# A change to a kernel

A Trainium2 kernel in raw Bass. Each change is traced through the code before it is run; then its result is given, and at the end why.

## The inputs

From the reference program:

~~~python
kernel_name = 'mk_adj_seq_d2_adj_r2_7f30c1'
~~~

The reference program's inputs, by name, type and shape:

~~~text
x: float32 [32, 256, 256]
adj: int32 [32, 256, 256]
L0_gnn_Wq: float32 [256, 256]
L0_gnn_Wk: float32 [256, 256]
L0_gnn_Wv: float32 [256, 256]
L0_gnn_Wo: float32 [256, 256]
L0_gnn_bo: float32 [256]
L0_gnn_gamma: float32 [256]
L0_gnn_beta: float32 [256]
L1_gnn_W: float32 [512, 256]
L1_gnn_b: float32 [256]
L1_gnn_gamma: float32 [256]
L1_gnn_beta: float32 [256]
~~~

## The kernel

This version passes the check below.

~~~python
from contextlib import ExitStack
import concourse.bass as bass
from concourse import mybir
F32 = mybir.dt.float32
F32R = mybir.dt.float32r
BF16 = mybir.dt.bfloat16
I32 = mybir.dt.int32
ALU = mybir.AluOpType
ACT = mybir.ActivationFunctionType
P = 128
MASKED = -(2.0 ** 100)
LN_EPS = 1e-5
DEGREE_EPS = 1e-13
def gnn_kernel(nc: bass.Bass, x, adj, Wq, Wk, Wv, Wo, bo, gamma0, beta0, W1, b1, gamma1, beta1, out):
    G, N, D = x.shape
    T = N // P
    C = D // P
    J = 2
    SCALE = float(D) ** -0.5
    ROOT = float(D) ** -0.5
    assert T == 2 and C == 2 and N == D == 256 and W1.shape[0] == J * D
    FIRST, LAST = -1, G + 2
    LOOP_FIRST = 5
    LOOP_PAIRS = (G - 3 - LOOP_FIRST) // 2
    LOOP_END = LOOP_FIRST + 2 * LOOP_PAIRS
    with ExitStack() as ctx:
        def sb(name, shape, dt=F32):
            return ctx.enter_context(nc.sbuf_tensor(name, shape, dt))
        def sem(name):
            return ctx.enter_context(nc.semaphore(name))
        def split_pair(name, shape):
            return sb(name + "_hi", shape, F32R), sb(name + "_lo", shape, F32R)
        ident = sb("ident", [P, P])
        ident_b = sb("ident_b", [P, P], BF16)
        ones_b = sb("ones_b", [P, 1], BF16)
        minus_half, eps_c = (sb(n, [P, 2 * T]) for n in ("minus_half", "eps_c"))
        wq_s, wk_s, wv_s, wo_s = (sb(n, [P, C, D]) for n in ("wq_s", "wk_s", "wv_s", "wo_s"))
        wqT, wkT, wvT = (sb(n, [P, C, D]) for n in ("wqT", "wkT", "wvT"))
        w1_s = sb("w1_s", [P, J * C, D])
        wqk_hi, wqk_lo = split_pair("wqk", [P, C, D])
        wvo_hi, wvo_lo = split_pair("wvo", [P, C, D])
        w1_hi, w1_lo = split_pair("w1", [P, J * C, D])
        bo_r, gamma0_r, beta0_r, gamma1_r, beta1_r = (
            sb(n, [P, T, D]) for n in ("bo_r", "gamma0_r", "beta0_r", "gamma1_r", "beta1_r"))
        b1_r = sb("b1_r", [P, D])
        x_s = sb("x_s", [P, 2, T, D])
        adj_s = sb("adj_s", [P, 2, T, N], I32)
        kind = sb("kind", [P, T, N], BF16)
        no_edge = sb("no_edge", [P, 2, T, N], BF16)
        maskT = sb("maskT", [P, 2, T, J, N], F32R)
        x_bo = sb("x_bo", [P, 2, T, D])
        xT_hi, xT_lo = split_pair("xT", [P, C, N])
        qT_hi, qT_lo = split_pair("qT", [P, C, N])
        v_hi, v_lo = split_pair("v", [P, T, D])
        neg_score = sb("neg_score", [P, T, N])
        neg_max = sb("neg_max", [P, T])
        prob = sb("prob", [P, T, N])
        prob_sum = sb("prob_sum", [P, 2, T])
        inv_sum = sb("inv_sum", [P, T])
        pT_hi, pT_lo = split_pair("pT", [P, T, N])
        y0 = sb("y0", [P, T, D])
        h = sb("h", [P, 2, T, D])
        h_hi, h_lo = split_pair("h", [P, T, D])
        nb_hi, nb_lo = split_pair("nb", [P, C, J * N])
        degree = sb("degree", [P, T * J])
        inv_degree = sb("inv_degree", [P, 2, T * J])
        z_a = sb("z_a", [P, T, D])
        z_b = sb("z_b", [P, T, D])
        y1 = sb("y1", [P, 2, T, D])
        square = sb("square", [P, 2 * T, D])
        ln_sum = sb("ln_sum", [P, 2, 2 * T])
        neg_mean = sb("neg_mean", [P, 2, 2 * T])
        scaled_mean = sb("scaled_mean", [P, 2, 2 * T])
        var = sb("var", [P, 2, 2 * T])
        var_eps = sb("var_eps", [P, 2 * T])
        rstd = sb("rstd", [P, 2, 2 * T])
        shift = sb("shift", [P, 2, 2 * T])
        bank = [ctx.enter_context(nc.psum_tensor(f"bank{i}", [P, 512], F32)) for i in range(8)]
        BQ, BV, BS, BZ0, BZ1, BN0, BN1, BO0 = bank
        q_ps = pT_ps = BQ
        v_ps = xT_ps = BV
        s_ps = BS
        deg_ps = BS[:, 0:T * J]
        z_ps = [BZ0, BZ1]
        o_ps = [BO0, BZ0]
        kindT_ps = BO0[:, :].bitcast(BF16)[:, 0:T * N]
        nb_ps = [BN0, BN1]
        qk_in, vo_in, w1_in, vectors_in = (sem(n) for n in ("qk_in", "vo_in", "w1_in", "vectors_in"))
        x_in = [sem("x_in0"), sem("x_in1")]
        adj_in = [sem("adj_in0"), sem("adj_in1")]
        stored = [sem("stored0"), sem("stored1")]
        zeros_set, ident_set, const_set = sem("zeros_set"), sem("ident_set"), sem("const_set")
        wT_made, wT_out, w_made, w_hi_set, w_ready = (
            sem(n) for n in ("wT_made", "wT_out", "w_made", "w_hi_set", "w_ready"))
        xT_made, kindT_made, q_made, v_made, s_made, z_made, pT_made, o_made, nb_made, deg_made = (
            sem(n) for n in ("xT_made", "kindT_made", "q_made", "v_made", "s_made", "z_made",
                             "pT_made", "o_made", "nb_made", "deg_made"))
        q_hi_set, v_hi_set, xT_hi_set, pT_hi_set, nb_hi_set, h_hi_set = (
            sem(n) for n in ("q_hi_set", "v_hi_set", "xT_hi_set", "pT_hi_set", "nb_hi_set", "h_hi_set"))
        prob_set = sem("prob_set")
        squares_set = [sem("squares0_set"), sem("squares1_set")]
        norm_set = [sem("norm0_set"), sem("norm1_set")]
        kind_set, no_edge_set, masks_set, q_lo_set, v_lo_set, xT_lo_set, pT_lo_set, nb_lo_set = (
            sem(n) for n in ("kind_set", "no_edge_set", "masks_set", "q_lo_set", "v_lo_set",
                             "xT_lo_set", "pT_lo_set", "nb_lo_set"))
        mean_set = [sem("mean0_set"), sem("mean1_set")]
        neg_mean_set = [sem("neg_mean0_set"), sem("neg_mean1_set")]
        scored, inv_sum_set, degree_set, inv_degree_set, z_a_set, z_b_set, y0_set, y1_set = (
            sem(n) for n in ("scored", "inv_sum_set", "degree_set", "inv_degree_set", "z_a_set",
                             "z_b_set", "y0_set", "y1_set"))
        x_bo_set, scaled0, h_set, h_lo_set, scaled1, out_set = (
            sem(n) for n in ("x_bo_set", "scaled0", "h_set", "h_lo_set", "scaled1", "out_set"))
        var_set = [sem("var0_set"), sem("var1_set")]
        rstd_set = [sem("rstd0_set"), sem("rstd1_set")]
        shift_set = [sem("shift0_set"), sem("shift1_set")]
        def there(c):
            return 0 <= c < G
        def wait(eng, s, value):
            if not isinstance(value, int) or value > 0:
                eng.wait_ge(s, value)
        def steps(eng, step):
            for c in range(FIRST, LOOP_FIRST):
                step(0, c)
            with eng.Fori(0, LOOP_PAIRS) as pair:
                for b in range(2):
                    step(2 * pair, LOOP_FIRST + b)
            for c in range(LOOP_END, LAST + 1):
                step(0, c)
        def dma_count(p, c):
            return 8 * p + 16 * (c // 2 + 1)
        VECTORS_IN = 16 * (5 * T + 1)
        block = ctx.enter_context(nc.Block())
        @block.sync
        def _(sp):
            def load(p, c):
                sp.dma_start(x_s[:, c % 2, :, :], x[p + c].rearrange("(t p) d -> p t d", p=P))\
                  .then_inc(x_in[c % 2], 16)
            def load_adj(p, c):
                sp.dma_start(adj_s[:, c % 2, :, :], adj[p + c].rearrange("(t p) m -> p t m", p=P))\
                  .then_inc(adj_in[c % 2], 16)
            for w, s in ((Wq, wq_s), (Wk, wk_s)):
                sp.dma_start(s[:, :, :], w.rearrange("(c p) e -> p c e", p=P)).then_inc(qk_in, 16)
            load(0, 0)
            load_adj(0, 0)
            load(0, 1)
            load_adj(0, 1)
            def step(p, c):
                if there(c + 3):
                    wait(sp, xT_made, p + c + 2)
                    wait(sp, x_bo_set, p + c + 2)
                    load(p, c + 3)
                    wait(sp, kind_set, p + c + 2)
                    load_adj(p, c + 3)
                if there(c - 3):
                    wait(sp, out_set, p + c - 2)
                    sp.dma_start(out[p + c - 3].rearrange("(t p) d -> p t d", p=P),
                                 y1[:, (c - 3) % 2, :, :]).then_inc(stored[(c - 3) % 2], 16)
            steps(sp, step)
            for s in stored:
                sp.wait_ge(s, 16 * (G // 2))
        @block.tensor
        def _(pe):
            def product(dst, lhs, rhs, first, last):
                (a_hi, a_lo), (b_hi, b_lo) = lhs, rhs
                pe.matmul(dst, a_lo, b_hi, start=first, stop=False)
                pe.matmul(dst, a_hi, b_lo, start=False, stop=False)
                return pe.matmul(dst, a_hi, b_hi, start=False, stop=last)
            pe.wait_ge(ident_set, 1)
            for n, (w, ps) in enumerate(((wq_s, BQ), (wk_s, BV), (wv_s, BS))):
                pe.wait_ge(qk_in if n < 2 else vo_in, 32)
                for k in range(C):
                    for e in range(C):
                        mm = pe.transpose(ps[:, e * D + k * P:e * D + (k + 1) * P],
                                          w[:, k, e * P:(e + 1) * P], ident[:, :])
                mm.then_inc(wT_made, 1)
            for n, (lhs, rhs, ps) in enumerate(((wqT, wkT, BZ0), (wvT, wo_s, BZ1))):
                pe.wait_ge(wT_out, 2 + n)
                for k in range(C):
                    for e in range(C):
                        mm = pe.matmul(ps[:, k * D:(k + 1) * D], lhs[:, e, k * P:(k + 1) * P],
                                       rhs[:, e, :], start=(e == 0), stop=(e == C - 1))
                mm.then_inc(w_made, 1)
            def z_tile(p, c, t):
                for j in range(J):
                    for d in range(C):
                        cols = slice(j * N + t * P, j * N + (t + 1) * P)
                        mm = product(z_ps[t][:, j * D:(j + 1) * D],
                                     (nb_hi[:, d, cols], nb_lo[:, d, cols]),
                                     (w1_hi[:, j * C + d, :], w1_lo[:, j * C + d, :]),
                                     d == 0, d == C - 1)
                mm.then_inc(z_made, 1)
            def nb_chunk(p, c, d):
                wait(pe, nb_lo_set, C * (p + c - 1) + d + 1)
                for n, part in enumerate((h_lo, h_hi)):
                    for m in range(T):
                        mm = pe.matmul(nb_ps[d][:, :], part[:, m, d * P:(d + 1) * P],
                                       maskT[:, c % 2, m, :, :].rearrange("p j n -> p (j n)"),
                                       start=(n == 0 and m == 0), stop=(n == 1 and m == T - 1))
                mm.then_inc(nb_made, 1)
            def step(p, c):
                if there(c):
                    if c == 0:
                        pe.wait_ge(w_ready, 3)
                    wait(pe, xT_lo_set, p + c + 1)
                    for d in range(C):
                        for k in range(C):
                            cols = slice(d * P, (d + 1) * P)
                            mm = product(q_ps[:, d * N:(d + 1) * N],
                                         (wqk_hi[:, k, cols], wqk_lo[:, k, cols]),
                                         (xT_hi[:, k, :], xT_lo[:, k, :]), k == 0, k == C - 1)
                    mm.then_inc(q_made, 1)
                if there(c - 2):
                    nb_chunk(p, c - 2, 1)
                if there(c):
                    for t in range(T):
                        for k in range(C):
                            rows = slice(t * P, (t + 1) * P)
                            mm = product(v_ps[:, t * D:(t + 1) * D],
                                         (xT_hi[:, k, rows], xT_lo[:, k, rows]),
                                         (wvo_hi[:, k, :], wvo_lo[:, k, :]), k == 0, k == C - 1)
                    mm.then_inc(v_made, 1)
                    wait(pe, q_lo_set, p + c + 1)
                    wait(pe, degree_set, p + c - 1)
                    for t in range(T):
                        for d in range(C):
                            rows = slice(t * P, (t + 1) * P)
                            mm = product(s_ps[:, t * N:(t + 1) * N],
                                         (qT_hi[:, d, rows], qT_lo[:, d, rows]),
                                         (xT_hi[:, d, :], xT_lo[:, d, :]), d == 0, d == C - 1)
                    mm.then_inc(s_made, 1)
                if there(c - 2):
                    wait(pe, nb_lo_set, C * (p + c - 1))
                    wait(pe, y0_set, T * min(c, G) if isinstance(p, int) else T * (p + c))
                    z_tile(p, c, 0)
                if there(c - 1):
                    wait(pe, masks_set, p + c)
                    wait(pe, scored, T * min(c + 1, G) if isinstance(p, int) else T * (p + c + 1))
                    for t in range(T):
                        for j in range(J):
                            for m in range(T):
                                mask_b = maskT[:, (c - 1) % 2, m, j, :].bitcast(BF16)[
                                    :, 2 * t * P + 1:2 * (t + 1) * P:2]
                                mm = pe.matmul(deg_ps[:, t * J + j:t * J + j + 1], mask_b, ones_b[:, :],
                                               start=(m == 0), stop=(m == T - 1))
                    mm.then_inc(deg_made, 1)
                if there(c):
                    wait(pe, prob_set, T * (p + c + 1))
                    for t in range(T):
                        for m in range(T):
                            mm = pe.transpose(pT_ps[:, m * N + t * P:m * N + (t + 1) * P],
                                              prob[:, t, m * P:(m + 1) * P], ident[:, :])
                    mm.then_inc(pT_made, 1)
                if there(c + 1):
                    wait(pe, x_in[(c + 1) % 2], dma_count(p, c + 1))
                    wait(pe, v_lo_set, p + c + 1)
                    if c == -1:
                        pe.wait_ge(wT_out, 3)
                    for t in range(T):
                        for k in range(C):
                            mm = pe.transpose(xT_ps[:, k * N + t * P:k * N + (t + 1) * P],
                                              x_s[:, (c + 1) % 2, t, k * P:(k + 1) * P], ident[:, :])
                    mm.then_inc(xT_made, 1)
                if there(c - 2):
                    wait(pe, z_b_set, T * (p + c - 2))
                    z_tile(p, c, 1)
                if there(c):
                    wait(pe, pT_lo_set, p + c + 1)
                    wait(pe, v_lo_set, p + c + 1)
                    wait(pe, masks_set, p + c + 1)
                    for t in range(T):
                        if t == 1:
                            wait(pe, z_b_set, T * (p + c - 2) + 1)
                            wait(pe, y0_set, T * (p + c))
                        for m in range(T):
                            rows = slice(t * P, (t + 1) * P)
                            mm = product(o_ps[t][:, 0:D], (pT_hi[:, m, rows], pT_lo[:, m, rows]),
                                         (v_hi[:, m, :], v_lo[:, m, :]), m == 0, m == T - 1)
                        mm.then_inc(o_made, 1)
                if there(c - 1):
                    wait(pe, h_hi_set, p + c)
                    wait(pe, h_lo_set, p + c)
                    nb_chunk(p, c - 1, 0)
                if there(c + 1):
                    wait(pe, kind_set, p + c + 2)
                    if c == -1:
                        pe.wait_ge(ident_set, 2)
                    wait(pe, y0_set, T * (p + c) + 1)
                    for t in range(T):
                        for m in range(T):
                            mm = pe.transpose(kindT_ps[:, m * N + t * P:m * N + (t + 1) * P],
                                              kind[:, t, m * P:(m + 1) * P], ident_b[:, :])
                    mm.then_inc(kindT_made, 1)
            steps(pe, step)
        @block.scalar
        def _(act):
            for w, s in ((Wv, wv_s), (Wo, wo_s)):
                act.dma_start(s[:, :, :], w.rearrange("(c p) e -> p c e", p=P)).then_inc(vo_in, 16)
            act.dma_start(w1_s[:, :, :], W1.rearrange("(c p) e -> p c e", p=P)).then_inc(w1_in, 16)
            for v, s in ((bo, bo_r), (gamma0, gamma0_r), (beta0, beta0_r), (gamma1, gamma1_r), (beta1, beta1_r)):
                for t in range(T):
                    act.dma_start(s[:, t, :], v.partition_broadcast(P)).then_inc(vectors_in, 16)
            act.dma_start(b1_r[:, :], b1.partition_broadcast(P)).then_inc(vectors_in, 16)
            act.wait_ge(w1_in, 16)
            act.activation(w1_hi[:, :, :], w1_s[:, :, :], ACT.Copy).then_inc(w_hi_set, 1)
            for n, (hi, ps) in enumerate(((wqk_hi, BZ0), (wvo_hi, BZ1))):
                act.wait_ge(w_made, n + 1)
                act.activation(hi[:, :, :].rearrange("p c n -> p (c n)"), ps[:, :], ACT.Copy)\
                   .then_inc(w_hi_set, 1)
            def flat(a):
                return a[:, :, :].rearrange("p c n -> p (c n)")
            def norm(layer, p, g, t):
                y = y0[:, t, :] if layer == 0 else y1[:, g % 2, t, :]
                col = T * layer + t
                wait(act, shift_set[layer], p + g + 1)
                act.activation(y, y, ACT.Identity, bias=shift[:, g % 2, col:col + 1],
                               scale=rstd[:, g % 2, col:col + 1]).then_inc(norm_set[layer], 1)
            def squares(layer, p, g):
                y = y0[:, :, :] if layer == 0 else y1[:, g % 2, :, :]
                wait(act, mean_set[layer], p + g + 1)
                for t in range(T):
                    col = T * layer + t
                    act.activation(square[:, col, :], y[:, t, :], ACT.Square, scale=ROOT,
                                   bias=scaled_mean[:, g % 2, col:col + 1],
                                   accum_out=var[:, g % 2, col:col + 1]).then_inc(squares_set[layer], 1)
            def step(p, c):
                if there(c - 1):
                    squares(0, p, c - 1)
                if there(c - 2):
                    wait(act, nb_made, C * (p + c - 2) + 1)
                    act.activation(nb_hi[:, 0, :], nb_ps[0][:, :], ACT.Copy).then_inc(nb_hi_set, 1)
                if there(c):
                    wait(act, q_made, p + c + 1)
                    act.activation(flat(qT_hi), q_ps[:, :], ACT.Copy).then_inc(q_hi_set, 1)
                if there(c - 2):
                    wait(act, nb_made, C * (p + c - 1))
                    act.activation(nb_hi[:, 1, :], nb_ps[1][:, :], ACT.Copy).then_inc(nb_hi_set, 1)
                if there(c - 1):
                    norm(0, p, c - 1, 0)
                if there(c):
                    wait(act, v_made, p + c + 1)
                    act.activation(flat(v_hi), v_ps[:, :], ACT.Copy).then_inc(v_hi_set, 1)
                if there(c - 1):
                    norm(0, p, c - 1, 1)
                if there(c - 3):
                    squares(1, p, c - 3)
                if there(c):
                    for t in range(T):
                        wait(act, scored, T * (p + c) + t + 1)
                        act.activation(prob[:, t, :], neg_score[:, t, :], ACT.Exp, scale=-1.0,
                                       bias=neg_max[:, t:t + 1],
                                       accum_out=prob_sum[:, c % 2, t:t + 1]).then_inc(prob_set, 1)
                    wait(act, pT_made, p + c + 1)
                    act.activation(flat(pT_hi), pT_ps[:, :], ACT.Copy).then_inc(pT_hi_set, 1)
                if there(c - 1):
                    wait(act, h_set, p + c)
                    wait(act, nb_made, C * (p + c - 1))
                    act.activation(flat(h_hi), h[:, (c - 1) % 2, :, :].rearrange("p t d -> p (t d)"),
                                   ACT.Copy).then_inc(h_hi_set, 1)
                if there(c + 1):
                    wait(act, xT_made, p + c + 2)
                    act.activation(flat(xT_hi), xT_ps[:, :], ACT.Copy).then_inc(xT_hi_set, 1)
                if there(c - 3):
                    for t in range(T):
                        norm(1, p, c - 3, t)
            steps(act, step)
        @block.vector
        def _(dve):
            def flat(a):
                return a[:, :, :].rearrange("p c n -> p (c n)")
            def low(lo, full, hi):
                return dve.tensor_tensor(lo, full, hi.bitcast(F32), ALU.subtract)
            for n, (wT, ps) in enumerate(((wqT, BQ), (wkT, BV), (wvT, BS))):
                dve.wait_ge(wT_made, n + 1)
                dve.tensor_copy(flat(wT), ps[:, :]).then_inc(wT_out, 1)
            dve.wait_ge(w_hi_set, 1)
            low(flat(w1_lo), flat(w1_s), flat(w1_hi)).then_inc(w_ready, 1)
            for n, (lo, hi, ps) in enumerate(((wqk_lo, wqk_hi, BZ0), (wvo_lo, wvo_hi, BZ1))):
                dve.wait_ge(w_hi_set, n + 2)
                low(flat(lo), ps[:, :], flat(hi)).then_inc(w_ready, 1)
            dve.wait_ge(vectors_in, VECTORS_IN)
            def mask(p, c, j):
                ins = dve.tensor_scalar(maskT[:, c % 2, :, j, :],
                                        kindT_ps.rearrange("p (m n) -> p m n", m=T),
                                        float(j + 1), None, ALU.is_equal)
                if j == J - 1:
                    ins.then_inc(masks_set, 1)
            def edge_kind(p, c):
                wait(dve, adj_in[c % 2], dma_count(p, c))
                wait(dve, kindT_made, p + c)
                wait(dve, no_edge_set, p + c)
                dve.tensor_scalar(kind[:, :, :], adj_s[:, c % 2, :, :], -1.0, 3.0, ALU.max, ALU.min)\
                   .then_inc(kind_set, 1)
            def edge_mask(p, c):
                wait(dve, kind_set, p + c + 1)
                dve.tensor_scalar(no_edge[:, c % 2, :, :], kind[:, :, :], 0.0, MASKED,
                                  ALU.is_equal, ALU.mult).then_inc(no_edge_set, 1)
            def z_first(p, c, t):
                wait(dve, z_made, T * (p + c) + t + 1)
                wait(dve, inv_degree_set, p + c + 1)
                dve.scalar_tensor_tensor(out=z_a[:, t, :], in0=z_ps[t][:, 0:D],
                                         scalar=inv_degree[:, c % 2, t * J:t * J + 1], in1=b1_r[:, :],
                                         op0=ALU.mult, op1=ALU.add).then_inc(z_a_set, 1)
            def z_second(p, c, t):
                wait(dve, z_a_set, T * (p + c) + t + 1)
                dve.scalar_tensor_tensor(out=z_b[:, t, :], in0=z_ps[t][:, D:2 * D],
                                         scalar=inv_degree[:, c % 2, t * J + 1:t * J + 2],
                                         in1=z_a[:, t, :], op0=ALU.mult, op1=ALU.add).then_inc(z_b_set, 1)
            def relu_residual(p, c, t):
                wait(dve, z_b_set, T * (p + c) + t + 1)
                wait(dve, stored[c % 2], dma_count(p, c - 2))
                dve.scalar_tensor_tensor(out=y1[:, c % 2, t, :], in0=z_b[:, t, :], scalar=0.0,
                                         in1=h[:, c % 2, t, :], op0=ALU.max, op1=ALU.add,
                                         accum_out=ln_sum[:, c % 2, T + t:T + t + 1]).then_inc(y1_set, 1)
            def attention_residual(p, c, t):
                wait(dve, o_made, T * (p + c) + t + 1)
                wait(dve, inv_sum_set, p + c + 1)
                wait(dve, x_bo_set, p + c + 1)
                wait(dve, h_set, p + c)
                dve.scalar_tensor_tensor(out=y0[:, t, :], in0=o_ps[t][:, 0:D], scalar=inv_sum[:, t:t + 1],
                                         in1=x_bo[:, c % 2, t, :], op0=ALU.mult, op1=ALU.add,
                                         accum_out=ln_sum[:, c % 2, t:t + 1]).then_inc(y0_set, 1)
            def means(layer, p, g):
                s = slice(T * layer, T * (layer + 1))
                wait(dve, (y0_set, y1_set)[layer], T * (p + g + 1))
                wait(dve, shift_set[layer], p + g - 1)
                dve.tensor_scalar(scaled_mean[:, g % 2, s], ln_sum[:, g % 2, s], -ROOT / D, None, ALU.mult)\
                   .then_inc(mean_set[layer], 1)
                dve.tensor_scalar(neg_mean[:, g % 2, s], ln_sum[:, g % 2, s], -1.0 / D, None, ALU.mult)\
                   .then_inc(neg_mean_set[layer], 1)
            def step(p, c):
                if there(c + 1):
                    edge_kind(p, c + 1)
                if there(c - 2):
                    wait(dve, nb_hi_set, C * (p + c - 2) + 1)
                    low(nb_lo[:, 0, :], nb_ps[0][:, :], nb_hi[:, 0, :]).then_inc(nb_lo_set, 1)
                if there(c):
                    wait(dve, q_hi_set, p + c + 1)
                    low(flat(qT_lo), q_ps[:, :], flat(qT_hi)).then_inc(q_lo_set, 1)
                if there(c - 2):
                    wait(dve, nb_hi_set, C * (p + c - 1))
                    low(nb_lo[:, 1, :], nb_ps[1][:, :], nb_hi[:, 1, :]).then_inc(nb_lo_set, 1)
                if there(c):
                    wait(dve, kindT_made, p + c + 1)
                    wait(dve, nb_made, C * (p + c - 1))
                    wait(dve, deg_made, p + c - 1)
                    mask(p, c, 0)
                    wait(dve, v_hi_set, p + c + 1)
                    low(flat(v_lo), v_ps[:, :], flat(v_hi)).then_inc(v_lo_set, 1)
                    dve.wait_ge(vectors_in, VECTORS_IN)
                    wait(dve, s_made, p + c + 1)
                    wait(dve, no_edge_set, p + c + 1)
                    for t in range(T):
                        dve.tensor_tensor_reduce(out=neg_score[:, t, :], in0=s_ps[:, t * N:(t + 1) * N],
                                                 in1=no_edge[:, c % 2, t, :], scale=-SCALE, scalar=3.0e38,
                                                 op0=ALU.add, op1=ALU.min,
                                                 accum_out=neg_max[:, t:t + 1]).then_inc(scored, 1)
                    mask(p, c, 1)
                if there(c - 2):
                    z_first(p, c - 2, 0)
                if there(c - 1):
                    wait(dve, deg_made, p + c)
                    dve.tensor_scalar(degree[:, :], deg_ps, DEGREE_EPS, None, ALU.add).then_inc(degree_set, 1)
                if there(c + 1):
                    edge_mask(p, c + 1)
                if there(c - 2):
                    z_second(p, c - 2, 0)
                if there(c - 1):
                    wait(dve, degree_set, p + c)
                    dve.reciprocal(inv_degree[:, (c - 1) % 2, :], degree[:, :]).then_inc(inv_degree_set, 1)
                if there(c - 2):
                    relu_residual(p, c - 2, 0)
                if there(c):
                    wait(dve, pT_hi_set, p + c + 1)
                    low(flat(pT_lo), pT_ps[:, :], flat(pT_hi)).then_inc(pT_lo_set, 1)
                    wait(dve, prob_set, T * (p + c + 1))
                    dve.reciprocal(inv_sum[:, :], prob_sum[:, c % 2, :]).then_inc(inv_sum_set, 1)
                if there(c + 1):
                    wait(dve, xT_hi_set, p + c + 2)
                    low(flat(xT_lo), xT_ps[:, :], flat(xT_hi)).then_inc(xT_lo_set, 1)
                if there(c - 2):
                    z_first(p, c - 2, 1)
                if there(c):
                    attention_residual(p, c, 0)
                if there(c - 2):
                    z_second(p, c - 2, 1)
                if there(c):
                    attention_residual(p, c, 1)
                if there(c - 2):
                    relu_residual(p, c - 2, 1)
                if there(c):
                    means(0, p, c)
                if there(c - 2):
                    means(1, p, c - 2)
            steps(dve, step)
        @block.gpsimd
        def _(pool):
            for n, m in enumerate((ident, ident_b)):
                pool.memset(m[:, :], 0.0).then_inc(zeros_set, 1)
                pool.wait_ge(zeros_set, n + 1)
                pool.affine_select(out=m[:, :], in_=m[:, :], compare_op=ALU.not_equal, fill=1.0, base=0,
                                   pattern=[[-1, P]], channel_multiplier=1).then_inc(ident_set, 1)
            pool.memset(ones_b[:, :], 1.0).then_inc(const_set, 1)
            for m, value in ((minus_half, -0.5), (eps_c, LN_EPS)):
                pool.memset(m[:, :], value).then_inc(const_set, 1)
            pool.wait_ge(const_set, 3)
            pool.wait_ge(vectors_in, VECTORS_IN)
            def statistics(layer, p, g):
                s = slice(T * layer, T * (layer + 1))
                wait(pool, squares_set[layer], T * (p + g + 1))
                pool.tensor_tensor(var_eps[:, s], var[:, g % 2, s], eps_c[:, s], ALU.add)\
                    .then_inc(var_set[layer], 1)
                wait(pool, var_set[layer], p + g + 1)
                pool.tensor_tensor(rstd[:, g % 2, s], var_eps[:, s], minus_half[:, s], ALU.pow)\
                    .then_inc(rstd_set[layer], 1)
                wait(pool, rstd_set[layer], p + g + 1)
                wait(pool, neg_mean_set[layer], p + g + 1)
                pool.tensor_tensor(shift[:, g % 2, s], neg_mean[:, g % 2, s], rstd[:, g % 2, s], ALU.mult)\
                    .then_inc(shift_set[layer], 1)
            def step(p, c):
                if there(c - 1):
                    statistics(0, p, c - 1)
                if there(c + 1):
                    g = (c + 1) % 2
                    wait(pool, x_in[g], dma_count(p, c + 1))
                    wait(pool, y0_set, T * (p + c))
                    pool.tensor_tensor(x_bo[:, g, :, :], x_s[:, g, :, :], bo_r[:, :, :], ALU.add)\
                        .then_inc(x_bo_set, 1)
                if there(c - 1):
                    g = (c - 1) % 2
                    wait(pool, norm_set[0], T * (p + c))
                    pool.tensor_tensor(y0[:, :, :], y0[:, :, :], gamma0_r[:, :, :], ALU.mult)\
                        .then_inc(scaled0, 1)
                    wait(pool, scaled0, p + c)
                    wait(pool, y1_set, T * (p + c - 2))
                    pool.tensor_tensor(h[:, g, :, :], y0[:, :, :], beta0_r[:, :, :], ALU.add)\
                        .then_inc(h_set, 1)
                if there(c - 3):
                    statistics(1, p, c - 3)
                if there(c - 1):
                    wait(pool, h_hi_set, p + c)
                    wait(pool, nb_made, C * (p + c - 1))
                    pool.tensor_tensor(h_lo[:, :, :], h[:, g, :, :], h_hi[:, :, :].bitcast(F32),
                                       ALU.subtract).then_inc(h_lo_set, 1)
                if there(c - 3):
                    y = y1[:, (c - 3) % 2, :, :]
                    wait(pool, norm_set[1], T * (p + c - 2))
                    pool.tensor_tensor(y, y, gamma1_r[:, :, :], ALU.mult).then_inc(scaled1, 1)
                    wait(pool, scaled1, p + c - 2)
                    pool.tensor_tensor(y, y, beta1_r[:, :, :], ALU.add).then_inc(out_set, 1)
            steps(pool, step)
_INS = ['x', 'adj', 'L0_gnn_Wq', 'L0_gnn_Wk', 'L0_gnn_Wv', 'L0_gnn_Wo', 'L0_gnn_bo', 'L0_gnn_gamma',
        'L0_gnn_beta', 'L1_gnn_W', 'L1_gnn_b', 'L1_gnn_gamma', 'L1_gnn_beta']
def kernel(**inputs):
    import numpy as _np
    import concourse.bacc as _bacc
    from concourse import mybir as _mybir
    from concourse.bass_utils import run_bass_kernel_spmd as _run
    nc = _bacc.Bacc("TRN2", target_bir_lowering=False, num_devices=1)
    arrays, args = {}, []
    for name in _INS:
        a = _np.ascontiguousarray(inputs[name])
        arrays[f"in_{name}_dram"] = a
        args.append(nc.dram_tensor(f"in_{name}_dram", a.shape, _mybir.dt.from_np(a.dtype),
                                   kind="ExternalInput").ap())
    args.append(nc.dram_tensor("out_dram", inputs["x"].shape, _mybir.dt.float32, kind="ExternalOutput").ap())
    gnn_kernel(nc, *args)
    r = _run(nc, [arrays], core_ids=[0])
    return r.results[0]["out_dram"]
~~~

## The check

Each version is built for the chip and then run in the instruction-level simulator with its race detector on. The run must end, and the outputs must be finite and agree with the reference within bounds. A version can fail by a data race, a semaphore race, a deadlock, NaN or inf, wrong values, a read of memory that it has not written, or a refusal by the build. The simulator fills memory that was never written with NaN and refuses most reads of bytes that still belong to an earlier tile.

## Change 1, to the kernel above

~~~diff
--- before.py
+++ after.py
@@ -118,8 +118,10 @@
         def wait(eng, s, value):
             if not isinstance(value, int) or value > 0:
                 eng.wait_ge(s, value)
-        def steps(eng, step):
-            for c in range(FIRST, LOOP_FIRST):
+        def steps(eng, step, after_first=lambda: None):
+            step(0, FIRST)
+            after_first()
+            for c in range(FIRST + 1, LOOP_FIRST):
                 step(0, c)
             with eng.Fori(0, LOOP_PAIRS) as pair:
                 for b in range(2):
@@ -160,38 +162,43 @@
                 sp.wait_ge(s, 16 * (G // 2))
         @block.tensor
         def _(pe):
-            def product(dst, lhs, rhs, first, last):
-                (a_hi, a_lo), (b_hi, b_lo) = lhs, rhs
-                pe.matmul(dst, a_lo, b_hi, start=first, stop=False)
-                pe.matmul(dst, a_hi, b_lo, start=False, stop=False)
-                return pe.matmul(dst, a_hi, b_hi, start=False, stop=last)
+            def product(dst, terms, lo_set, count):
+                for n, ((a_hi, _), (b_hi, b_lo)) in enumerate(terms):
+                    pe.matmul(dst, a_hi, b_lo, start=(n == 0), stop=False)
+                    pe.matmul(dst, a_hi, b_hi, start=False, stop=False)
+                wait(pe, lo_set, count)
+                for n, ((_, a_lo), (b_hi, _)) in enumerate(terms):
+                    mm = pe.matmul(dst, a_lo, b_hi, start=False, stop=(n == len(terms) - 1))
+                return mm
             pe.wait_ge(ident_set, 1)
-            for n, (w, ps) in enumerate(((wq_s, BQ), (wk_s, BV), (wv_s, BS))):
+            for n, (w, ps) in enumerate(((wq_s, BS), (wk_s, BN0), (wv_s, BN1))):
                 pe.wait_ge(qk_in if n < 2 else vo_in, 32)
                 for k in range(C):
                     for e in range(C):
                         mm = pe.transpose(ps[:, e * D + k * P:e * D + (k + 1) * P],
                                           w[:, k, e * P:(e + 1) * P], ident[:, :])
                 mm.then_inc(wT_made, 1)
-            for n, (lhs, rhs, ps) in enumerate(((wqT, wkT, BZ0), (wvT, wo_s, BZ1))):
-                pe.wait_ge(wT_out, 2 + n)
-                for k in range(C):
-                    for e in range(C):
-                        mm = pe.matmul(ps[:, k * D:(k + 1) * D], lhs[:, e, k * P:(k + 1) * P],
-                                       rhs[:, e, :], start=(e == 0), stop=(e == C - 1))
-                mm.then_inc(w_made, 1)
+            def weight_products():
+                for n, (lhs, rhs, ps) in enumerate(((wqT, wkT, BZ0), (wvT, wo_s, BZ1))):
+                    pe.wait_ge(wT_out, 2 + n)
+                    for k in range(C):
+                        for e in range(C):
+                            mm = pe.matmul(ps[:, k * D:(k + 1) * D], lhs[:, e, k * P:(k + 1) * P],
+                                           rhs[:, e, :], start=(e == 0), stop=(e == C - 1))
+                    mm.then_inc(w_made, 1)
             def z_tile(p, c, t):
                 for j in range(J):
-                    for d in range(C):
-                        cols = slice(j * N + t * P, j * N + (t + 1) * P)
-                        mm = product(z_ps[t][:, j * D:(j + 1) * D],
-                                     (nb_hi[:, d, cols], nb_lo[:, d, cols]),
-                                     (w1_hi[:, j * C + d, :], w1_lo[:, j * C + d, :]),
-                                     d == 0, d == C - 1)
+                    cols = slice(j * N + t * P, j * N + (t + 1) * P)
+                    mm = product(z_ps[t][:, j * D:(j + 1) * D],
+                                 [((nb_hi[:, d, cols], nb_lo[:, d, cols]),
+                                   (w1_hi[:, j * C + d, :], w1_lo[:, j * C + d, :])) for d in range(C)],
+                                 nb_lo_set, C * (p + c - 1))
                 mm.then_inc(z_made, 1)
             def nb_chunk(p, c, d):
                 wait(pe, nb_lo_set, C * (p + c - 1) + d + 1)
-                for n, part in enumerate((h_lo, h_hi)):
+                for n, part in enumerate((h_hi, h_lo)):
+                    if d == 0:
+                        wait(pe, (h_hi_set, h_lo_set)[n], p + c + 1)
                     for m in range(T):
                         mm = pe.matmul(nb_ps[d][:, :], part[:, m, d * P:(d + 1) * P],
                                        maskT[:, c % 2, m, :, :].rearrange("p j n -> p (j n)"),
@@ -200,36 +207,39 @@
             def step(p, c):
                 if there(c):
                     if c == 0:
-                        pe.wait_ge(w_ready, 3)
+                        pe.wait_ge(w_ready, 1)
                     wait(pe, xT_lo_set, p + c + 1)
                     for d in range(C):
-                        for k in range(C):
-                            cols = slice(d * P, (d + 1) * P)
-                            mm = product(q_ps[:, d * N:(d + 1) * N],
-                                         (wqk_hi[:, k, cols], wqk_lo[:, k, cols]),
-                                         (xT_hi[:, k, :], xT_lo[:, k, :]), k == 0, k == C - 1)
+                        cols = slice(d * P, (d + 1) * P)
+                        mm = product(q_ps[:, d * N:(d + 1) * N],
+                                     [((wqk_hi[:, k, cols], wqk_lo[:, k, cols]),
+                                       (xT_hi[:, k, :], xT_lo[:, k, :])) for k in range(C)], w_ready, 1)
                     mm.then_inc(q_made, 1)
                 if there(c - 2):
                     nb_chunk(p, c - 2, 1)
                 if there(c):
-                    for t in range(T):
-                        for k in range(C):
-                            rows = slice(t * P, (t + 1) * P)
-                            mm = product(v_ps[:, t * D:(t + 1) * D],
-                                         (xT_hi[:, k, rows], xT_lo[:, k, rows]),
-                                         (wvo_hi[:, k, :], wvo_lo[:, k, :]), k == 0, k == C - 1)
+                    if c == 0:
+                        pe.wait_ge(w_ready, 2)
+                    for t in range(T):
+                        rows = slice(t * P, (t + 1) * P)
+                        mm = product(v_ps[:, t * D:(t + 1) * D],
+                                     [((xT_hi[:, k, rows], xT_lo[:, k, rows]),
+                                       (wvo_hi[:, k, :], wvo_lo[:, k, :])) for k in range(C)],
+                                     xT_lo_set, p + c + 1)
                     mm.then_inc(v_made, 1)
-                    wait(pe, q_lo_set, p + c + 1)
+                    wait(pe, q_hi_set, p + c + 1)
                     wait(pe, degree_set, p + c - 1)
                     for t in range(T):
-                        for d in range(C):
-                            rows = slice(t * P, (t + 1) * P)
-                            mm = product(s_ps[:, t * N:(t + 1) * N],
-                                         (qT_hi[:, d, rows], qT_lo[:, d, rows]),
-                                         (xT_hi[:, d, :], xT_lo[:, d, :]), d == 0, d == C - 1)
+                        rows = slice(t * P, (t + 1) * P)
+                        mm = product(s_ps[:, t * N:(t + 1) * N],
+                                     [((qT_hi[:, d, rows], qT_lo[:, d, rows]),
+                                       (xT_hi[:, d, :], xT_lo[:, d, :])) for d in range(C)],
+                                     q_lo_set, p + c + 1)
                     mm.then_inc(s_made, 1)
                 if there(c - 2):
-                    wait(pe, nb_lo_set, C * (p + c - 1))
+                    if c == 2:
+                        pe.wait_ge(w_ready, 3)
+                    wait(pe, nb_hi_set, C * (p + c - 1))
                     wait(pe, y0_set, T * min(c, G) if isinstance(p, int) else T * (p + c))
                     z_tile(p, c, 0)
                 if there(c - 1):
@@ -243,6 +253,14 @@
                                 mm = pe.matmul(deg_ps[:, t * J + j:t * J + j + 1], mask_b, ones_b[:, :],
                                                start=(m == 0), stop=(m == T - 1))
                     mm.then_inc(deg_made, 1)
+                if there(c + 1):
+                    wait(pe, x_in[(c + 1) % 2], dma_count(p, c + 1))
+                    wait(pe, v_lo_set, p + c + 1)
+                    for t in range(T):
+                        for k in range(C):
+                            mm = pe.transpose(xT_ps[:, k * N + t * P:k * N + (t + 1) * P],
+                                              x_s[:, (c + 1) % 2, t, k * P:(k + 1) * P], ident[:, :])
+                    mm.then_inc(xT_made, 1)
                 if there(c):
                     wait(pe, prob_set, T * (p + c + 1))
                     for t in range(T):
@@ -250,35 +268,24 @@
                             mm = pe.transpose(pT_ps[:, m * N + t * P:m * N + (t + 1) * P],
                                               prob[:, t, m * P:(m + 1) * P], ident[:, :])
                     mm.then_inc(pT_made, 1)
-                if there(c + 1):
-                    wait(pe, x_in[(c + 1) % 2], dma_count(p, c + 1))
-                    wait(pe, v_lo_set, p + c + 1)
-                    if c == -1:
-                        pe.wait_ge(wT_out, 3)
-                    for t in range(T):
-                        for k in range(C):
-                            mm = pe.transpose(xT_ps[:, k * N + t * P:k * N + (t + 1) * P],
-                                              x_s[:, (c + 1) % 2, t, k * P:(k + 1) * P], ident[:, :])
-                    mm.then_inc(xT_made, 1)
                 if there(c - 2):
                     wait(pe, z_b_set, T * (p + c - 2))
                     z_tile(p, c, 1)
                 if there(c):
-                    wait(pe, pT_lo_set, p + c + 1)
+                    wait(pe, pT_hi_set, p + c + 1)
                     wait(pe, v_lo_set, p + c + 1)
                     wait(pe, masks_set, p + c + 1)
                     for t in range(T):
                         if t == 1:
                             wait(pe, z_b_set, T * (p + c - 2) + 1)
                             wait(pe, y0_set, T * (p + c))
-                        for m in range(T):
-                            rows = slice(t * P, (t + 1) * P)
-                            mm = product(o_ps[t][:, 0:D], (pT_hi[:, m, rows], pT_lo[:, m, rows]),
-                                         (v_hi[:, m, :], v_lo[:, m, :]), m == 0, m == T - 1)
+                        rows = slice(t * P, (t + 1) * P)
+                        mm = product(o_ps[t][:, 0:D],
+                                     [((pT_hi[:, m, rows], pT_lo[:, m, rows]),
+                                       (v_hi[:, m, :], v_lo[:, m, :])) for m in range(T)],
+                                     pT_lo_set, p + c + 1)
                         mm.then_inc(o_made, 1)
                 if there(c - 1):
-                    wait(pe, h_hi_set, p + c)
-                    wait(pe, h_lo_set, p + c)
                     nb_chunk(p, c - 1, 0)
                 if there(c + 1):
                     wait(pe, kind_set, p + c + 2)
@@ -290,7 +297,7 @@
                             mm = pe.transpose(kindT_ps[:, m * N + t * P:m * N + (t + 1) * P],
                                               kind[:, t, m * P:(m + 1) * P], ident_b[:, :])
                     mm.then_inc(kindT_made, 1)
-            steps(pe, step)
+            steps(pe, step, weight_products)
         @block.scalar
         def _(act):
             for w, s in ((Wv, wv_s), (Wo, wo_s)):
@@ -300,12 +307,6 @@
                 for t in range(T):
                     act.dma_start(s[:, t, :], v.partition_broadcast(P)).then_inc(vectors_in, 16)
             act.dma_start(b1_r[:, :], b1.partition_broadcast(P)).then_inc(vectors_in, 16)
-            act.wait_ge(w1_in, 16)
-            act.activation(w1_hi[:, :, :], w1_s[:, :, :], ACT.Copy).then_inc(w_hi_set, 1)
-            for n, (hi, ps) in enumerate(((wqk_hi, BZ0), (wvo_hi, BZ1))):
-                act.wait_ge(w_made, n + 1)
-                act.activation(hi[:, :, :].rearrange("p c n -> p (c n)"), ps[:, :], ACT.Copy)\
-                   .then_inc(w_hi_set, 1)
             def flat(a):
                 return a[:, :, :].rearrange("p c n -> p (c n)")
             def norm(layer, p, g, t):
@@ -362,22 +363,27 @@
                 if there(c - 3):
                     for t in range(T):
                         norm(1, p, c - 3, t)
-            steps(act, step)
+            def weight_hi_parts():
+                for n, (hi, ps) in enumerate(((wqk_hi, BZ0), (wvo_hi, BZ1))):
+                    act.wait_ge(w_made, n + 1)
+                    act.activation(flat(hi), ps[:, :], ACT.Copy).then_inc(w_hi_set, 1)
+                act.wait_ge(w1_in, 16)
+                act.activation(flat(w1_hi), flat(w1_s), ACT.Copy).then_inc(w_hi_set, 1)
+            steps(act, step, weight_hi_parts)
         @block.vector
         def _(dve):
             def flat(a):
                 return a[:, :, :].rearrange("p c n -> p (c n)")
             def low(lo, full, hi):
                 return dve.tensor_tensor(lo, full, hi.bitcast(F32), ALU.subtract)
-            for n, (wT, ps) in enumerate(((wqT, BQ), (wkT, BV), (wvT, BS))):
+            for n, (wT, ps) in enumerate(((wqT, BS), (wkT, BN0), (wvT, BN1))):
                 dve.wait_ge(wT_made, n + 1)
                 dve.tensor_copy(flat(wT), ps[:, :]).then_inc(wT_out, 1)
-            dve.wait_ge(w_hi_set, 1)
-            low(flat(w1_lo), flat(w1_s), flat(w1_hi)).then_inc(w_ready, 1)
-            for n, (lo, hi, ps) in enumerate(((wqk_lo, wqk_hi, BZ0), (wvo_lo, wvo_hi, BZ1))):
-                dve.wait_ge(w_hi_set, n + 2)
-                low(flat(lo), ps[:, :], flat(hi)).then_inc(w_ready, 1)
-            dve.wait_ge(vectors_in, VECTORS_IN)
+            def weight_lo_parts():
+                for n, (lo, full, hi) in enumerate(((wqk_lo, BZ0[:, :], wqk_hi), (wvo_lo, BZ1[:, :], wvo_hi),
+                                                    (w1_lo, flat(w1_s), w1_hi))):
+                    dve.wait_ge(w_hi_set, n + 1)
+                    low(flat(lo), full, flat(hi)).then_inc(w_ready, 1)
             def mask(p, c, j):
                 ins = dve.tensor_scalar(maskT[:, c % 2, :, j, :],
                                         kindT_ps.rearrange("p (m n) -> p m n", m=T),
@@ -491,7 +497,7 @@
                     means(0, p, c)
                 if there(c - 2):
                     means(1, p, c - 2)
-            steps(dve, step)
+            steps(dve, step, weight_lo_parts)
         @block.gpsimd
         def _(pool):
             for n, m in enumerate((ident, ident_b)):
~~~

### Trace

1. The hunks in order.
- `steps` gains `after_first`, called after `step(0, FIRST)`.
- PE `product` now takes a term list. It issues hi·lo and hi·hi, waits on `lo_set`, then issues lo·hi.
- Weight transposes move from BQ, BV, BS to BS, BN0, BN1. `weight_products` (BZ0, BZ1) becomes a callback.
- `z_tile` uses the new product with `nb_lo_set`, and `nb_chunk` reads h_hi before h_lo, with waits inside.
- Step waits: `w_ready` is 1 at q, 2 at v and 3 at c == 2. s enters on `q_hi_set`, z on `nb_hi_set`, o on `pT_hi_set`.
- xT transposes (BV) move ahead of the pT transposes (BQ) and lose the `wT_out` 3 wait.
- ACT and DVE weight splits become callbacks in the order wqk, wvo, w1. The early DVE `vectors_in` wait goes.

2. Startup order. PE transposes wq, wk, wv into BS, BN0, BN1, giving `wT_made` 3. DVE copies all three out before its `steps`, giving `wT_out` 3. PE step(-1) waits for x_in0 at 16, transposes x into BV, waits `kind_set` 1 and writes kindT into BO0. DVE step(-1) runs edge_kind(0), edge_mask(0), then xT_lo(0) after ACT's xT_hi. ACT step(-1) needs only `xT_made` 1. Nothing there needs a weight part, so the callbacks are reached on all three engines.

3. Is the removed `wT_out` 3 wait needed? It protected BV from DVE's copy of wkT. BV now carries no weight, and neither does BQ. BS is first rewritten by s at c = 0, and BN0 by nb_chunk at c = 1. Both follow `pe.wait_ge(wT_out, 2 + n)` with n = 1, which means all three copies are complete.

4. Callback counts. PE: `w_made` 1 is BZ0 and 2 is BZ1. ACT: `w_made` 1 gives wqk_hi and `w_hi_set` 1, `w_made` 2 gives wvo_hi and 2, `w1_in` 16 gives w1_hi and 3. DVE waits n + 1 and makes wqk_lo, wvo_lo, w1_lo as `w_ready` 1, 2, 3. At c = 0, q reads wqk under `w_ready` 1 and v reads wvo_lo as its first right operand under 2. z first reads w1 at c = 2 under 3. All three match. BZ0 and BZ1 are next written by o_ps[1] at c = 0 and by z at c = 2, both after `w_ready` 2, so the ACT and DVE reads of those banks are over.

5. Does DVE read a vector too early? Its first use is b1_r in z_first at c = 2. The retained `dve.wait_ge(vectors_in, VECTORS_IN)` in step 0 precedes it. bo_r, gamma and beta belong to Pool, whose own wait stays.

6. Accumulation flags. The Trainium skill's PSUM page says a first_mm clears the bits of the whole bank over the written quadrants. For q, d = 0 issues 6 matmuls on columns 0:256, the first with start, and finishes before d = 1 starts on 256:512. The bits cleared then belong to a finished sum, whose data stays. v (t), s (t) and z (j) behave likewise. In o each t has its own bank. The wait inside a group lets no other PE instruction in between, so two groups are never open in one bank. In nb_chunk the start falls on h_hi with m = 0 and the stop on h_lo with m = 1.

7. Product operands against waits.
- q: the right side xT_lo is under the entry wait `xT_lo_set` c+1; the left lo is wqk_lo.
- v: the right lo is wvo_lo; xT_lo is already complete.
- s: right xT_lo is complete, left qT_hi is under `q_hi_set`, and qT_lo is under the inner `q_lo_set` c+1.
- z: nb_hi is under `nb_hi_set` C(c-1), both chunks of graph c-2; nb_lo is under the inner wait of the same count.
- o: v_lo is under `v_lo_set`, pT_hi under its own semaphore, pT_lo under the inner one.
No lo part is read ahead of its wait.

8. Did the later waits expose a bank? s writes BS while DVE reads BQ for q_lo, which are different banks. BS's old readers are covered by `degree_set` c-1 and by the previous `scored`. pT rewrites BQ: `prob_set` implies `scored`, then `s_made`, which came after the inner q_lo wait. o t = 0 writes BO0 while DVE may read BQ for pT_lo; DVE's mask reads of BO0 are closed by `masks_set` c+1. o t = 1 writes BZ0 after `z_b_set` T(c-2)+1. The next q rewrites BQ after the inner `pT_lo_set`. z tile 0 writes BZ0 after `y0_set` T·c.

9. xT moved earlier. It overwrites BV after `v_lo_set` c+1; v_lo itself followed v_hi, so both readers are done. ACT overwrites xT_hi only after `xT_made` c+2, and that signal follows s(c), the last reader, in PE order; the tensor page says matmuls complete in program order. DVE's xT_lo write waits on `xT_hi_set`, so it is behind the same point. Could waiting for x(c+1) before pT(c) form a cycle? SP loads it in step c-2, needing `xT_made` c, `x_bo_set` c and, for SP's adj load, `kind_set` c, all produced in earlier steps. DVE makes v_lo before it waits `s_made`. No edge returns from pT(c).

10. h parts. nb_chunk(p, c-1, 0) waits h_hi and then h_lo at p + c, the old counts. The d = 1 chunk comes later on PE. ACT and Pool overwrite h_hi and h_lo only after `nb_made` C(c-1), which covers both chunks; that also orders Pool's read of h_hi before ACT's rewrite.

11. Middle trip, c = 5: PE waits xT_lo 6, nb_lo 8 for chunk 1 of graph 3, then q_hi 6, q_lo 6, nb_hi 8, deg, xT(6) after v_lo 6, pT after prob 12, z(1) after z_b 6, and o. ACT gives nb_hi 8 in step 5 before v_hi, and DVE gives nb_lo 8 before mask and v_lo. Everything is reachable. Last trips: at c = G, z waits nb_hi 2(G-1), produced by the same step's ACT; c = G+1 waits 2G, the final total. c = G+2 has no PE work.

12. Build side. Bank shapes are unchanged, the flattened w1 is [128, 1024] on both sides, and the inner waits use expressions of a kind already present in the loop. No allocation was added. ones_b is still ordered before deg, through x_bo_set and y0_set at step 0.

13. Weighing: no fault was found. The riskiest new access is the s and o products starting on hi parts alone. It is closed by `wait(pe, lo_set, count)` before the lo matmuls, with `masks_set` and `z_b_set` covering the o banks. The forecast is a pass.

Verdict before the run: it passes the check (chance of passing: 93 in 100).

### Result

The version failed with a data race.

~~~text
PsumBankConflict: PSUM bank conflict (core 0): PE WRITE(bank3) and the earlier DVE READ(bank3) both use PSUM bank 3, partitions 0-31, and nothing orders them: the earlier instruction is DVE instruction #917 and engine PE is only synchronized with DVE instructions through #914.
Prior Instruction I-2655 : DVE TensorScalarPtr wait:S[z_a_set]>=61 out=[dt.float32@z_b_set:[[512, 128], [1, 256]]] in=[dt.float32@bank3_set+256:[[512, 128], [1, 256]], dt.float32@inv_degree_set+1:[[8, 128], [1, 1]], dt.float32@z_a_set:[[512, 128], [1, 256]]] op0=AluOpType.mult reverse0=False op1=AluOpType.add reverse1=False apply_transpose=False is_tensor_scalar_addr=False is_scalar_tensor_tensor=True is_tensor_tensor_scan=False negate_second_output=False  update:S[z_b_set]++1
Current Instruction I-1541 :  PE Matmult wait:S[y0_set]>=64 out=[dt.float32@bank3_set:[[512, 128], [1, 256]]] in=[dt.float32r@w1_lo_set:[[1024, 128], [1, 256]], dt.float32r@nb_hi_set:[[1024, 128], [1, 128]]] start_tensor_calc=True stop_tensor_calc=False tile_size=(128, 128) tile_position=(0, 0) 
~~~

## Trying a fix

The PE write of bank3 (BZ0) reads nb_hi and w1_lo under `y0_set` 64: tile 0 of z. The earlier DVE read at column 256, waiting `z_a_set` 61 = 2*30 + 0 + 1, is z_second for graph 30, tile 0, in step 32. The write is therefore step 33, graph 31, and `T * min(c, G)` is capped at 64, so G is 32. DVE reaches `y0_set` 64 in step 31, before that read. The old entry wait on `nb_lo_set` 64 covered it, since DVE makes that part in step 33. Replacing it by `nb_hi_set` left only ACT's signal. The inner wait comes after the first writes. The repair must supply DVE's last read of BZ0: `z_b_set` T*(c-3)+1, here 61. That keeps the early hi start. Tile 1 already waits for `z_b_set`.

~~~diff
--- before.py
+++ after.py
@@ -241,4 +241,5 @@
                         pe.wait_ge(w_ready, 3)
                     wait(pe, nb_hi_set, C * (p + c - 1))
+                    wait(pe, z_b_set, T * (p + c - 3) + 1)
                     wait(pe, y0_set, T * min(c, G) if isinstance(p, int) else T * (p + c))
                     z_tile(p, c, 0)
~~~

At step 33 the new wait asks for 61, the increment of the very read named. At c = 2 its value is -1 and is skipped; at c = 3 it is 1, given in DVE's step 2, so no cycle arises. Uncounted increments follow the counted ones on DVE, as with the existing `z_b_set` wait for o. The other hi-first entries keep their bank waits. Only the last steps remain unseen, so a hidden second fault is unlikely. Chance of passing: 95 in 100.

The patched version passed the check.

The pass confirms that `z_b_set` orders the reported pair; the patched version was not run on a chip. The patch cures the race. Up to c = G the added wait orders nothing new, because `y0_set` already stands behind the same reads. At c = G + 1 it gives up only the overlap of the first hi products with DVE's work up to the end of graph 30's `z_second` on tile 0, `z_first` on that tile included. No other place in the code shows this slip.

## Why change 1 failed

The rule that decides is that two engines' accesses to one bank and quadrant need an order, whatever the columns. The Trainium skill's PSUM page says an overlap raises `PSUM_COLLISION` and can give wrong reads. The j = 0 products also overwrite the columns of `z_first`, equally unordered. A chip can be harmed when DVE lags (not run).

The trace in hindsight. Step 8 failed: "z tile 0 writes BZ0 after `y0_set` T·c." The line reads `T * min(c, G) if isinstance(p, int) else T * (p + c)`. At c = G + 1 the wait is 2G, not 2(G + 1). In middle trips the cover comes from `attention_residual(p, c, 1)` of DVE step c - 1, behind `z_second` of graph c - 3. No attention residual runs in DVE step G.

Step 11 did visit c = G + 1 but checked only that `nb_hi_set` 2G is reachable, never which reader of BZ0 was still open. Its middle trip also gives a wrong count: "nb_lo 8 for chunk 1 of graph 3" should be 6, since `nb_chunk` waits for `C * (p + c - 1) + d + 1` with c = 3 and d = 1. The same wait is only 62 at step c = 33, too early to cover the read. Step 7 treated the swap of `nb_lo_set` for `nb_hi_set` as a matter of operands alone. Asking what else the old entry wait ordered, with `min(c, G)` put in, would have shown the race before the run.

To carry over. When a wait on one engine's semaphore is moved later or replaced by another engine's, list every access, read or write, to a bank or a buffer, that the old wait also ordered. Find what still orders each of them at every step, the drain steps included, where another wait may be capped, as by `min(c, G)`.
